# First version of a hand-synchronised two-phase kernel: grouped conv, FFN with mixed LoRA, and residual

A Trainium2 kernel in raw Bass, reviewed for correctness before it was run.

## The reference

~~~python
import numpy as np
import jax
import jax.numpy as jnp
def _softmax(x, axis=-1):
    return jax.nn.softmax(x, axis=axis)
def _gelu(x):
    return jax.nn.gelu(x, approximate=True)
def _silu(x):
    return jax.nn.silu(x)
def _sigmoid(x):
    return jax.nn.sigmoid(x)
def _layernorm(x, axis=-1, eps=1e-05):
    m = jnp.mean(x, axis=axis, keepdims=True)
    v = jnp.var(x, axis=axis, keepdims=True)
    return (x - m) / jnp.sqrt(v + eps)
def _scatter_add(tgt, idx, src, axis=0):
    return tgt.at[idx].add(src)
def _segment_sum(src, seg, n):
    return jax.ops.segment_sum(src, seg, n)
kernel_name = 'mk_adaln_ffn_d1_seqx_r2_ff45a4'
def setup_inputs(seed: int=0):
    np.random.seed(seed)
    _w = jnp.asarray
    def _rec_inputs():
        import jax
        import jax.numpy as jnp
        _rk = jax.random.key(seed)
        x = -0.000125 + 0.9999 * jax.random.normal(jax.random.fold_in(_rk, 1), (32, 128, 2048), jnp.float32)
        _lenS = 128 - jax.random.randint(jax.random.fold_in(_rk, 7), (32,), 0, max(1, 128 // 4) + 1, jnp.int32)
        _lenS2 = 128 - jax.random.randint(jax.random.fold_in(_rk, 8), (32,), 0, max(1, 128 // 4) + 1, jnp.int32)
        cond_128 = 0.0061147 + 1.02565 * jax.random.normal(jax.random.fold_in(_rk, 11), (32, 128), jnp.float32)
        fside_S_0 = -0.022604 + 0.987366 * jax.random.normal(jax.random.fold_in(_rk, 12), (128,), jnp.float32)
        return (x, cond_128, fside_S_0)
    x, cond_128, fside_S_0 = _rec_inputs()
    def _L0_cond_setup():
        import jax, jax.numpy as jnp
        import numpy as np
        from jax import lax
        N, C_IN, L = (32, 128, 2048)
        C_OUT, K, GROUPS = (128, 9, 4)
        C_DIM, PAD, STRIDE = (128, 4, 1)
        key = jax.random.key(seed)
        k1, k2, k3, k4, k5 = jax.random.split(key, 5)
        x = jax.random.normal(k1, (N, C_IN, L), dtype=jnp.float32)
        c = jax.random.normal(k2, (N, C_DIM), dtype=jnp.float32)
        weight = jax.random.normal(k3, (C_OUT, C_IN // GROUPS, K), dtype=jnp.float32)
        c_weight = jax.random.normal(k4, (C_OUT, C_DIM), dtype=jnp.float32)
        bias = jax.random.normal(k5, (C_OUT,), dtype=jnp.float32)
        return {'x': x, 'c': c, 'weight': weight, 'c_weight': c_weight, 'bias': bias}
    _L0_cond_all = _L0_cond_setup()
    _L0_cond_in = {k: v for k, v in _L0_cond_all.items() if k in ('weight', 'c_weight')}
    del _L0_cond_all
    def _L0_ffn_setup():
        import jax, jax.numpy as jnp
        import numpy as np
        B, T, D_IN, D_OUT = (8, 1024, 2048, 2048)
        N_LORAS, RANK = (16, 32)
        SCALING = 1.0
        key = jax.random.key(seed)
        ks = jax.random.split(key, 8)
        std = 1.0 / D_IN ** 0.5
        x = jax.random.normal(ks[0], (B, T, D_IN), dtype=jnp.float32)
        idx = jax.random.randint(ks[1], (B,), 0, N_LORAS)
        gate = jax.nn.one_hot(idx, N_LORAS, dtype=jnp.float32)
        kernel = jax.random.normal(ks[2], (D_IN, D_OUT), dtype=jnp.float32) * std
        bias = jnp.zeros((D_OUT,), dtype=jnp.float32)
        lora_A = jax.random.normal(ks[3], (N_LORAS, RANK, D_IN), dtype=jnp.float32) * std
        lora_B = jax.random.normal(ks[4], (N_LORAS, D_OUT, RANK), dtype=jnp.float32) * 0.01
        lora_A_shared = jax.random.normal(ks[5], (RANK, D_IN), dtype=jnp.float32) * std
        lora_B_shared = jax.random.normal(ks[6], (D_OUT, RANK), dtype=jnp.float32) * 0.01
        return {'x': x, 'gate': gate, 'kernel': kernel, 'bias': bias, 'lora_A': lora_A, 'lora_B': lora_B, 'lora_A_shared': lora_A_shared, 'lora_B_shared': lora_B_shared}
    _L0_ffn_all = _L0_ffn_setup()
    _L0_ffn_in = {k: v for k, v in _L0_ffn_all.items() if k in ('gate', 'kernel', 'bias', 'lora_A', 'lora_B', 'lora_A_shared', 'lora_B_shared')}
    del _L0_ffn_all
    return {'x': x, 'cond_128': cond_128, 'fside_S_0': fside_S_0, 'L0_cond_weight': _L0_cond_in['weight'], 'L0_cond_c_weight': _L0_cond_in['c_weight'], 'L0_ffn_gate': _L0_ffn_in['gate'], 'L0_ffn_kernel': _L0_ffn_in['kernel'], 'L0_ffn_bias': _L0_ffn_in['bias'], 'L0_ffn_lora_A': _L0_ffn_in['lora_A'], 'L0_ffn_lora_B': _L0_ffn_in['lora_B'], 'L0_ffn_lora_A_shared': _L0_ffn_in['lora_A_shared'], 'L0_ffn_lora_B_shared': _L0_ffn_in['lora_B_shared']}
def reference(x, cond_128, fside_S_0, L0_cond_weight, L0_cond_c_weight, L0_ffn_gate, L0_ffn_kernel, L0_ffn_bias, L0_ffn_lora_A, L0_ffn_lora_B, L0_ffn_lora_A_shared, L0_ffn_lora_B_shared):
    import jax
    import jax.numpy as jnp
    def _L0_cond_ref(x, c, weight, c_weight, bias):
        import jax, jax.numpy as jnp
        import numpy as np
        from jax import lax
        N, C_IN, L = (32, 128, 2048)
        C_OUT, K, GROUPS = (128, 9, 4)
        C_DIM, PAD, STRIDE = (128, 4, 1)
        out = lax.conv_general_dilated(x, weight, window_strides=(STRIDE,), padding=[(PAD, PAD)], dimension_numbers=('NCH', 'OIH', 'NCH'), feature_group_count=GROUPS)
        ctx = jnp.einsum('nd,od->no', c, c_weight)
        out = out + ctx[:, :, None] + bias[None, :, None]
        return out
    def _L0_ffn_ref(x, gate, kernel, bias, lora_A, lora_B, lora_A_shared, lora_B_shared):
        import jax, jax.numpy as jnp
        import numpy as np
        B, T, D_IN, D_OUT = (8, 1024, 2048, 2048)
        N_LORAS, RANK = (16, 32)
        SCALING = 1.0
        base_out = jnp.matmul(x, kernel) + bias
        b = gate.shape[0]
        x_flat = x.reshape(b, -1, x.shape[-1])
        A_eff = jnp.einsum('bn,nri->bri', gate, lora_A)
        B_eff = jnp.einsum('bn,nor->bor', gate, lora_B)
        Ax = jnp.einsum('bri,bti->btr', A_eff, x_flat)
        delta_flat = jnp.einsum('bor,btr->bto', B_eff, Ax)
        Ax_s = jnp.einsum('ri,bti->btr', lora_A_shared, x_flat)
        delta_flat = delta_flat + jnp.einsum('or,btr->bto', lora_B_shared, Ax_s)
        delta = delta_flat.reshape(x.shape[:-1] + (kernel.shape[-1],))
        return base_out + (SCALING * delta).astype(base_out.dtype)
    x = x + _L0_ffn_ref(_L0_cond_ref(x, cond_128, L0_cond_weight, L0_cond_c_weight, fside_S_0), L0_ffn_gate, L0_ffn_kernel, L0_ffn_bias, L0_ffn_lora_A, L0_ffn_lora_B, L0_ffn_lora_A_shared, L0_ffn_lora_B_shared)
    return x
_drawn_inputs = setup_inputs
def setup_inputs(seed=0):
    import zlib
    import numpy as np
    out = dict(_drawn_inputs(seed))
    spreads = {'L0_ffn_bias': (0.0, 0.8)}
    factors = {}
    for name, (base, spread) in spreads.items():
        noise = np.random.default_rng([zlib.crc32(name.encode()), seed]).standard_normal(out[name].shape)
        drawn = base * np.exp(spread * noise) if base else spread * noise
        out[name] = jnp.asarray(drawn.astype(out[name].dtype))
    for name, factor in factors.items():
        out[name] = (out[name] * factor).astype(out[name].dtype)
    return out
~~~

## The kernel

A first version; none has passed the check yet.

The kernel runs the grouped conv as a four-way polyphase matmul, turns its output on the PE, and feeds it to the FFN product. Float32r hi/lo splits stand in for fp32. W does not fit whole, so the contraction runs in two halves of 1024, and phase 1 reloads the partial output and partial LoRA projection from DRAM. Gate-mixed A and B matrices are built once in a setup section. Bias and LoRA enter phase 1 as one 65-row matmul against `b_mat`, whose last row meets a row of ones in `ax`.

~~~python
from contextlib import ExitStack
import concourse.bass as bass
from concourse import mybir
F32 = mybir.dt.float32
F32R = mybir.dt.float32r
ALU = mybir.AluOpType
AX_X = mybir.AxisListType.X
P = 128
NS, CH, L = 32, 128, 2048
GR, TAPS, PAD = 4, 9, 4
GC = CH // GR
S4 = 4
HALF = L // 2
NQ = HALF // S4
QC = NQ // P
NCH = HALF // P
XW = HALF + PAD
XQ = NQ + 2
MB = L // 512
NB, RANK, NL = 8, 32, 16
SPB = NS // NB
R2 = 2 * RANK
TILES = 2 * NS
def build(nc, x, cond, conv_bias, conv_w, c_weight, gate, W, ffn_bias, lora_A, lora_B, lora_As, lora_Bs, out):
    mixed_A = nc.dram_tensor("mixed_A", (2, P, NCH, NB * RANK), F32, kind="Internal").ap()
    shared_A = nc.dram_tensor("shared_A", (P, 2 * NCH, RANK), F32, kind="Internal").ap()
    mixed_B = nc.dram_tensor("mixed_B", (NB * RANK, L), F32, kind="Internal").ap()
    shared_B = nc.dram_tensor("shared_B", (RANK, L), F32, kind="Internal").ap()
    partial_ax = nc.dram_tensor("partial_ax", (NS, R2, P), F32, kind="Internal").ap()
    with ExitStack() as ctx:
        def sb(name, shape, dt=F32):
            return ctx.enter_context(nc.sbuf_tensor(name, shape, dt))
        def sem(name):
            return ctx.enter_context(nc.semaphore(name))
        w_hi = sb("w_hi", [P, NCH, L], F32R)
        w_lo = sb("w_lo", [P, NCH, L], F32R)
        y_t = sb("y_t", [P, NCH, 2, P], F32R)
        stage = sb("stage", [P, 2, L])
        x_raw = sb("x_raw", [P, 4, XW])
        cv_xq = sb("cv_xq", [P, GR * NQ + GR * XQ])
        x_hi = sb("x_hi", [P, GR, XQ], F32R)
        x_lo = sb("x_lo", [P, GR, XQ], F32R)
        cw_hi = sb("cw_hi", [P, 3, GR, P], F32R)
        cw_lo = sb("cw_lo", [P, 3, GR, P], F32R)
        b_mat = sb("b_mat", [P, L])
        w_raw = sb("w_raw", [P, L])
        a_raw = sb("a_raw", [P, NCH, R2])
        a_parts = sb("a_parts", [P, NCH, 2 * R2], F32R)
        ident = sb("ident", [P, P])
        ax_tmp = sb("ax_tmp", [R2, 2 * P])
        ax = sb("ax", [P, P])
        ax_prev = sb("ax_prev", [R2, P])
        ctx_bias = sb("ctx_bias", [P, NS, GR])
        bias_col = sb("bias_col", [P, GR])
        gate_sb = sb("gate_sb", [NB, NL])
        rep = sb("rep", [P, RANK])
        gate_col = sb("gate_col", [P, NL // 4 * NB])
        acc = ctx.enter_context(nc.psum_tensor("acc", [P, MB, 512], F32))
        cps = ctx.enter_context(nc.psum_tensor("cps", [P, GR, 512], F32))
        conv_out = cv_xq[:, 0:GR * NQ].rearrange("p (g q) -> p g q", g=GR)
        x_quads = cv_xq[:, GR * NQ:].rearrange("p (g q) -> p g q", g=GR)
        w_stage = [w_raw, b_mat]
        x_flat = x_raw[:].rearrange("p s w -> p (s w)")
        y_f32 = y_t[:].bitcast(F32)
        y_hi_out = y_t[:, :, 0, :].rearrange("p k (g o) -> p g k o", g=GR)
        y_lo_out = y_t[:, :, 1, :].rearrange("p k (g o) -> p g k o", g=GR)
        y_hi_in = y_f32[:, :, 0, :].rearrange("p k (g o) -> p g k o", g=GR)
        turned = cps[:, :, NQ:2 * NQ].rearrange("p g (k o) -> p g k o", o=GC)
        W_v = W.rearrange("(h c q s) m -> h c s q m", h=2, c=QC, s=S4)
        wpad = cv_xq[:, 0:15 * GC].rearrange("p (k i) -> p k i", i=GC)
        cwT4 = cv_xq[:, 480:992]
        condT = cv_xq[:, 992:1024]
        bt = cv_xq[:, 0:1024]
        a_stage = cv_xq[:, 0:1024]
        G = cv_xq[:, 1024:2048]
        wraw = b_mat[:, 0:GC * TAPS].rearrange("p (i k) -> p k i", k=TAPS)
        cw_raw = b_mat[:, 288:416]
        cond_raw = b_mat[0:NS, 416:544]
        gate_exp = a_raw[0:NB].rearrange("p a b -> p (a b)")
        b_stage = a_raw[:].rearrange("p a b -> p (a b)")
        loraA_buf = [stage[:, 0, :], stage[:, 1, :], x_flat[:, 0:2048], x_flat[:, 2048:4096]]
        loraB_buf = [loraA_buf[1], loraA_buf[2], loraA_buf[3], loraA_buf[0]]
        As_raw = stage[0:RANK, 0, :]
        Bs_raw = stage[:, 1, 0:512]
        Bs_out = stage[:, 1, 512:1024]
        as_stage = cv_xq[:, 0:512]
        small_in = sem("small_in")
        la_raw_in = [sem(f"la_raw_in{i}") for i in range(4)]
        lb_raw_in = [sem(f"lb_raw_in{i}") for i in range(4)]
        as_raw_in = sem("as_raw_in")
        bs_raw_in = sem("bs_raw_in")
        id_ready = sem("id_ready")
        wpad_zero = sem("wpad_zero")
        wpad_ready = sem("wpad_ready")
        gexp_ready = sem("gexp_ready")
        rep_ready = sem("rep_ready")
        cwt_done = sem("cwt_done")
        ctxt_done = sem("ctxt_done")
        ctxt_ready = sem("ctxt_ready")
        gcol_done = sem("gcol_done")
        gcol_ready = sem("gcol_ready")
        ctx_done = sem("ctx_done")
        ctx_ready = sem("ctx_ready")
        g_ready = sem("g_ready")
        cw_hi_ready = sem("cw_hi_ready")
        cw_lo_ready = sem("cw_lo_ready")
        amix_done = sem("amix_done")
        amix_copied = sem("amix_copied")
        amix_out = sem("amix_out")
        as_done = sem("as_done")
        as_copied = sem("as_copied")
        as_out = sem("as_out")
        bt_done = sem("bt_done")
        bt_ready = sem("bt_ready")
        bmix_done = sem("bmix_done")
        bmix_copied = sem("bmix_copied")
        bmix_out = sem("bmix_out")
        bs_done = sem("bs_done")
        bs_copied = sem("bs_copied")
        bs_out = sem("bs_out")
        edge_zero = sem("edge_zero")
        w_in = [sem("w_in0"), sem("w_in1")]
        w_hi_ready = sem("w_hi_ready")
        w_lo_ready = sem("w_lo_ready")
        w_chunk_used = sem("w_chunk_used")
        x_in = [sem(f"x_in{i}") for i in range(4)]
        xq_act = sem("xq_act")
        xq_dve = sem("xq_dve")
        x_hi_ready = sem("x_hi_ready")
        x_lo_ready = sem("x_lo_ready")
        conv_done = sem("conv_done")
        conv_copied = sem("conv_copied")
        turn_done = sem("turn_done")
        y_hi_ready = sem("y_hi_ready")
        y_lo_ready = sem("y_lo_ready")
        a_in = sem("a_in")
        as_in = sem("as_in")
        a_hi_ready = sem("a_hi_ready")
        a_lo_ready = sem("a_lo_ready")
        ax_done = sem("ax_done")
        ax_upper = sem("ax_upper")
        ax_sum = sem("ax_sum")
        ax_ready = sem("ax_ready")
        ax_stored = sem("ax_stored")
        axp_in = sem("axp_in")
        bs_in = sem("bs_in")
        b_in = sem("b_in")
        ffn_done = sem("ffn_done")
        out_dve = sem("out_dve")
        out_act = sem("out_act")
        stored = [sem("stored0"), sem("stored1")]
        part_in = [sem("part_in0"), sem("part_in1")]
        pre_added = sem("pre_added")
        def phases(eng, step):
            for ph in range(2):
                with eng.Fori(0, NB - 1) as i:
                    for j in range(SPB):
                        step(i, ph, j)
                for j in range(SPB):
                    step(NB - 1, ph, j)
        def load_x(eng, n, ph, slot):
            src = x[n][:, 0:XW] if ph == 0 else x[n][:, L - XW:L]
            eng.dma_start(x_raw[:, slot, :], src).then_inc(x_in[slot], 16)
        block = ctx.enter_context(nc.Block())
        @block.sync
        def _(sp):
            sp.dma_start(b_mat[:, 0:GC * TAPS], conv_w.rearrange("o i k -> o (i k)")).then_inc(small_in, 16)
            sp.dma_start(cw_raw, c_weight).then_inc(small_in, 16)
            sp.dma_start(cond_raw, cond).then_inc(small_in, 16)
            sp.dma_start(gate_sb[:], gate).then_inc(small_in, 16)
            with nc.allow_non_contiguous_dma(reason="128 bias values, one per partition"):
                for s in range(S4):
                    sp.dma_start(bias_col[s * GC:(s + 1) * GC, :],
                                 conv_bias.rearrange("(g o) -> o g", g=GR)).then_inc(small_in, 16)
            for k in range(4):
                sp.dma_start(loraA_buf[k], lora_A[4 * k:4 * k + 4].rearrange("n r l -> (n r) l")).then_inc(la_raw_in[k], 16)
            for k in range(4):
                sp.wait_ge(amix_copied, k + 1)
                sp.dma_start(mixed_A[k // 2, :, 4 * (k % 2):4 * (k % 2) + 4, :],
                             a_stage.rearrange("p (k n) -> p k n", k=4)).then_inc(amix_out, 16)
                if k == 3:
                    sp.dma_start(As_raw, lora_As).then_inc(as_raw_in, 16)
            def load_lora_B(k):
                for m in range(4):
                    sp.dma_start(loraB_buf[k][:, 512 * m:512 * m + 512].rearrange("p (n r) -> p n r", r=RANK),
                                 lora_B[:, (4 * k + m) * P:(4 * k + m + 1) * P, :].rearrange("n p r -> p n r")
                                 ).then_inc(lb_raw_in[k], 16)
            for k in range(3):
                load_lora_B(k)
            sp.wait_ge(as_done, 1)
            load_lora_B(3)
            sp.wait_ge(as_copied, 1)
            sp.dma_start(shared_A, as_stage.rearrange("p (k r) -> p k r", r=RANK)).then_inc(as_out, 16)
            for k in range(8):
                sp.wait_ge(bmix_copied, k + 1)
                sp.dma_start(mixed_B.rearrange("(t p) m -> p t m", p=P)[:, :, 256 * k:256 * k + 256],
                             b_stage.rearrange("p (t m) -> p t m", t=2)).then_inc(bmix_out, 16)
                if k == 1:
                    sp.dma_start(Bs_raw.rearrange("p (k r) -> p k r", r=RANK),
                                 lora_Bs.rearrange("(k p) r -> p k r", p=P)).then_inc(bs_raw_in, 16)
                if k == 3:
                    load_x(sp, 0, 0, 0)
                if k == 5:
                    load_x(sp, 1, 0, 1)
                    load_x(sp, 2, 0, 2)
            sp.wait_ge(bs_copied, 1)
            for k in range(4):
                sp.dma_start(shared_B.rearrange("r (j k m) -> k r j m", k=4, m=P)[k],
                             Bs_out[k * RANK:(k + 1) * RANK].rearrange("r (j m) -> r j m", m=P)).then_inc(bs_out, 16)
            sp.wait_ge(amix_out, 64)
            sp.wait_ge(as_out, 16)
            sp.wait_ge(bmix_out, 128)
            sp.dma_start(a_raw[:, :, RANK:R2], shared_A[:, 0:NCH, :]).then_inc(as_in, 16)
            sp.dma_start(a_raw[:, :, 0:RANK], mixed_A[0, :, :, 0:RANK]).then_inc(a_in, 16)
            def step(i, ph, j):
                t = 32 * ph + 4 * i + j
                n = 4 * i + j
                last = type(i) is int
                sp.wait_ge(out_dve, t)
                if not (last and j >= 1):
                    load_x(sp, n + 3, ph, (j + 3) % 4)
                elif ph == 0:
                    load_x(sp, j - 1, 1, (j + 3) % 4)
                if ph == 1 and not (last and j == 3):
                    sp.wait_ge(stored[(j + 1) % 2], 16 * (16 * ph + 2 * i + (j + 1) // 2))
                    sp.dma_start(stage[:, (j + 1) % 2, :], out[n + 1]).then_inc(part_in[(j + 1) % 2], 16)
                if ph == 0:
                    sp.wait_ge(ax_ready, t + 1)
                    sp.dma_start(partial_ax[n], ax[0:R2, :]).then_inc(ax_stored, 16)
                elif not (last and j == 3):
                    sp.wait_ge(ax_ready, t + 1)
                    sp.dma_start(ax_prev[:], partial_ax[n + 1]).then_inc(axp_in, 16)
                if ph == 1 and j == 0:
                    sp.dma_start(b_mat[0:RANK, :], mixed_B.rearrange("(b r) m -> b r m", r=RANK)[i]).then_inc(b_in, 16)
                if j == 0 and not (last and ph == 1):
                    sp.wait_ge(a_lo_ready, 8 * ph + i + 1)
                    if last:
                        sp.dma_start(a_raw[:, :, RANK:R2], shared_A[:, NCH:2 * NCH, :]).then_inc(as_in, 16)
                        sp.dma_start(a_raw[:, :, 0:RANK], mixed_A[1, :, :, 0:RANK]).then_inc(a_in, 16)
                    else:
                        sp.dma_start(a_raw[:, :, 0:RANK],
                                     mixed_A[ph].rearrange("p k (b r) -> b p k r", r=RANK)[i + 1]).then_inc(a_in, 16)
                sp.wait_ge(out_dve, t + 1)
                if ph == 0:
                    sp.wait_ge(out_act, t + 1)
                sp.dma_start(out[n], stage[:, j % 2, :]).then_inc(stored[j % 2], 16)
                if ph == 0 and last and j == 3:
                    sp.wait_ge(stored[0], 16 * 16)
                    sp.dma_start(stage[:, 0, :], out[0]).then_inc(part_in[0], 16)
                    sp.wait_ge(ax_stored, 16 * NS)
                    sp.dma_start(ax_prev[:], partial_ax[0]).then_inc(axp_in, 16)
                    sp.wait_ge(w_lo_ready, 2 * NCH)
                    sp.wait_ge(bs_out, 64)
                    sp.dma_start(b_mat[RANK:R2, :], shared_B).then_inc(bs_in, 16)
                    sp.dma_start(b_mat[R2:R2 + 1, :], ffn_bias.rearrange("(a m) -> a m", a=1)).then_inc(bs_in, 16)
            phases(sp, step)
            sp.wait_ge(stored[0], 16 * NS)
            sp.wait_ge(stored[1], 16 * NS)
        @block.gpsimd
        def _(pool):
            nc.gpsimd.memset(ident[:], 0.0).then_inc(id_ready, 1)
            pool.wait_ge(id_ready, 1)
            nc.gpsimd.affine_select(out=ident[:], in_=ident[:], compare_op=ALU.not_equal, fill=1.0, base=0,
                                    pattern=[[-1, P]], channel_multiplier=1).then_inc(id_ready, 1)
            nc.gpsimd.memset(ax[R2:R2 + 1, :], 1.0).then_inc(id_ready, 1)
            def step(i, ph, j):
                t = 4 * i + j
                pool.wait_ge(x_in[j], 16 * (8 + i + 1))
                pool.wait_ge(part_in[j % 2], 16 * (2 * i + j // 2 + 1))
                nc.gpsimd.tensor_tensor(stage[:, j % 2, HALF:L], stage[:, j % 2, HALF:L],
                                        x_raw[:, j, PAD:XW], ALU.add).then_inc(pre_added, 1)
            with pool.Fori(0, NB) as i:
                for j in range(SPB):
                    step(i, 1, j)
        @block.scalar
        def _(act):
            def load_w(k):
                if k >= 2:
                    act.wait_ge(w_lo_ready, k - 1)
                act.dma_start(w_stage[k % 2][:], W_v[k // NCH, k % NCH // S4, k % S4]).then_inc(w_in[k % 2], 16)
            def split_w(k):
                act.wait_ge(w_in[k % 2], 16 * (k // 2 + 1))
                if k == 2 * NCH - 1:
                    act.wait_ge(ffn_done, NS)
                elif k >= NCH:
                    act.wait_ge(w_chunk_used, k % NCH + 1)
                nc.scalar.copy(w_hi[:, k % NCH, :], w_stage[k % 2][:]).then_inc(w_hi_ready, 1)
            def x_rearrange(slot, in_value, t_plus_1, ph, first=False):
                act.wait_ge(x_in[slot], in_value)
                if not first:
                    act.wait_ge(x_lo_ready, t_plus_1 - 1)
                else:
                    act.wait_ge(edge_zero, 1)
                for g in range(2):
                    for r in range(S4):
                        ins = nc.scalar.copy(x_quads[r * GC:(r + 1) * GC, g, 1 - ph:1 - ph + NQ + 1],
                                             x_raw[g * GC:(g + 1) * GC, slot, r:XW:S4])
                ins.then_inc(xq_act, 1)
            def x_split(t_plus_1, first=False):
                act.wait_ge(xq_act, t_plus_1)
                act.wait_ge(xq_dve, t_plus_1)
                if not first:
                    act.wait_ge(conv_done, t_plus_1 - 1)
                nc.scalar.copy(x_hi[:], x_quads).then_inc(x_hi_ready, 1)
            def y_split(t_plus_1):
                act.wait_ge(turn_done, t_plus_1)
                nc.scalar.copy(y_hi_out, turned).then_inc(y_hi_ready, 1)
            def a_split(k_plus_1, as_value):
                act.wait_ge(a_in, 16 * k_plus_1)
                act.wait_ge(as_in, as_value)
                nc.scalar.copy(a_parts[:, :, 0:R2], a_raw[:]).then_inc(a_hi_ready, 1)
            load_w(0)
            act.wait_ge(cwt_done, 1)
            for d in range(3):
                ins = nc.scalar.copy(cw_hi[:, d].rearrange("p g (s o) -> p s g o", s=S4),
                                     cps[:, d, :].rearrange("p (s g o) -> p s g o", s=S4, g=GR))
            ins.then_inc(cw_hi_ready, 1)
            act.wait_ge(ctxt_done, 1)
            load_w(1)
            for k in range(NCH):
                split_w(k)
                if k + 2 < NCH:
                    load_w(k + 2)
            for k in range(8):
                act.wait_ge(bt_done, k + 1)
                if k == 0:
                    act.wait_ge(amix_out, 64)
                    act.wait_ge(as_out, 16)
                else:
                    act.wait_ge(bmix_done, k)
                nc.scalar.copy(bt, acc[:, 0:2, :].rearrange("p a n -> p (a n)")).then_inc(bt_ready, 1)
            x_rearrange(0, 16, 1, 0, first=True)
            x_split(1, first=True)
            x_rearrange(1, 16, 2, 0)
            x_split(2)
            y_split(1)
            a_split(1, 16)
            def step(i, ph, j):
                t = 32 * ph + 4 * i + j
                last = type(i) is int
                act.wait_ge(ax_done, t + 1)
                act.wait_ge(ax_ready, t)
                nc.scalar.copy(ax_tmp[:], cps[R2:P, 0, NQ:2 * NQ]).then_inc(ax_upper, 1)
                if ph == 0 and last and j == 2:
                    load_w(NCH)
                    load_w(NCH + 1)
                more = not (ph == 1 and last)
                if more or j < 2:
                    nph = 1 if last and j >= 2 else ph
                    x_rearrange((j + 2) % 4, 16 * (8 * ph + i + (j + 2) // 4 + 1), t + 3, nph)
                    x_split(t + 3)
                if j == 3 and more:
                    a_split(8 * ph + i + 2, 32 if last or ph == 1 else 16)
                if ph == 0 and last and j == 3:
                    for k in range(NCH, 2 * NCH):
                        split_w(k)
                        if k + 2 < 2 * NCH:
                            load_w(k + 2)
                if ph == 0:
                    act.wait_ge(ffn_done, t + 1)
                    act.wait_ge(stored[j % 2], 16 * (2 * i + j // 2))
                    nc.scalar.copy(stage[:, j % 2, HALF:L], acc[:, 2:4, :].rearrange("p a n -> p (a n)")
                                   ).then_inc(out_act, 1)
                if more or j < 3:
                    y_split(t + 2)
            phases(act, step)
        @block.vector
        def _(dve):
            V = nc.vector
            def split_w(k):
                dve.wait_ge(w_hi_ready, k + 1)
                V.tensor_tensor(w_lo[:, k % NCH, :], w_stage[k % 2][:], w_hi[:, k % NCH, :].bitcast(F32),
                                ALU.subtract).then_inc(w_lo_ready, 1)
            def x_rearrange(slot, in_value, t_plus_1, ph, first=False):
                dve.wait_ge(x_in[slot], in_value)
                if not first:
                    dve.wait_ge(x_hi_ready, t_plus_1 - 1)
                    dve.wait_ge(x_lo_ready, t_plus_1 - 1)
                for g in range(2, GR):
                    for r in range(S4):
                        ins = V.tensor_copy(x_quads[r * GC:(r + 1) * GC, g, 1 - ph:1 - ph + NQ + 1],
                                            x_raw[g * GC:(g + 1) * GC, slot, r:XW:S4])
                ins.then_inc(xq_dve, 1)
            def x_split(t_plus_1):
                dve.wait_ge(xq_dve, t_plus_1)
                dve.wait_ge(x_hi_ready, t_plus_1)
                V.tensor_tensor(x_lo[:], x_quads, x_hi[:].bitcast(F32), ALU.subtract).then_inc(x_lo_ready, 1)
            def conv_copy(n, t_plus_1):
                dve.wait_ge(conv_done, t_plus_1)
                bias = ctx_bias[:, n, :].unsqueeze(2).to_broadcast([P, GR, NQ])
                V.tensor_tensor(conv_out, cps[:, :, 0:NQ], bias, ALU.add).then_inc(conv_copied, 1)
            def y_split(t_plus_1):
                dve.wait_ge(y_hi_ready, t_plus_1)
                V.tensor_tensor(y_lo_out, turned, y_hi_in, ALU.subtract).then_inc(y_lo_ready, 1)
            def a_split(k_plus_1):
                dve.wait_ge(a_hi_ready, k_plus_1)
                V.tensor_tensor(a_parts[:, :, R2:2 * R2], a_raw[:], a_parts[:, :, 0:R2].bitcast(F32),
                                ALU.subtract).then_inc(a_lo_ready, 1)
            V.memset(wpad, 0.0).then_inc(wpad_zero, 1)
            dve.wait_ge(small_in, 16 * 8)
            dve.wait_ge(wpad_zero, 1)
            V.tensor_copy(wpad[:, 3:3 + TAPS, :], wraw).then_inc(wpad_ready, 1)
            V.tensor_copy(gate_exp.rearrange("b (n r) -> b n r", r=RANK),
                          gate_sb[:].unsqueeze(2).to_broadcast([NB, NL, RANK])).then_inc(gexp_ready, 1)
            dve.wait_ge(id_ready, 2)
            V.tensor_reduce(rep[:], ident[:].rearrange("p (a r) -> p r a", r=RANK), AX_X, ALU.add).then_inc(rep_ready, 1)
            dve.wait_ge(ctxt_done, 1)
            V.tensor_copy(cwT4.rearrange("p (g s o) -> p g s o", g=GR, s=S4),
                          acc[:, 0, 0:CH].rearrange("p (g o) -> p g o", g=GR).unsqueeze(2).to_broadcast([P, GR, S4, GC])
                          ).then_inc(ctxt_ready, 1)
            V.tensor_copy(condT, acc[:, 0, CH:CH + NS]).then_inc(ctxt_ready, 1)
            dve.wait_ge(gcol_done, 1)
            V.tensor_copy(gate_col[:], acc[:, 1, 0:32]).then_inc(gcol_ready, 1)
            dve.wait_ge(gcol_ready, 1)
            dve.wait_ge(rep_ready, 1)
            V.tensor_tensor(G.rearrange("p (c r) -> p c r", r=RANK),
                            gate_col[:].unsqueeze(2).to_broadcast([P, 32, RANK]),
                            rep[:].unsqueeze(1).to_broadcast([P, 32, RANK]), ALU.mult).then_inc(g_ready, 1)
            dve.wait_ge(ctx_done, 1)
            V.tensor_tensor(ctx_bias[:].rearrange("p n g -> p g n"),
                            acc[:, 2, 0:P].rearrange("p (g n) -> p g n", g=GR),
                            bias_col[:].unsqueeze(2).to_broadcast([P, GR, NS]), ALU.add).then_inc(ctx_ready, 1)
            dve.wait_ge(cw_hi_ready, 1)
            for d in range(3):
                ins = V.tensor_tensor(cw_lo[:, d].rearrange("p g (s o) -> p s g o", s=S4),
                                      cps[:, d, :].rearrange("p (s g o) -> p s g o", s=S4, g=GR),
                                      cw_hi[:, d].bitcast(F32).rearrange("p g (s o) -> p s g o", s=S4), ALU.subtract)
            ins.then_inc(cw_lo_ready, 1)
            for k in range(4):
                split_w(k)
            for k in range(4):
                dve.wait_ge(amix_done, k + 1)
                if k:
                    dve.wait_ge(amix_out, 16 * k)
                else:
                    dve.wait_ge(ctx_done, 1)
                V.tensor_copy(a_stage, cps[:, 2 * (k % 2):2 * (k % 2) + 2, :].rearrange("p a n -> p (a n)")
                              ).then_inc(amix_copied, 1)
                split_w(4 + k)
            dve.wait_ge(as_done, 1)
            dve.wait_ge(amix_out, 64)
            V.tensor_copy(as_stage, acc[:, 3, :]).then_inc(as_copied, 1)
            for k in range(8):
                dve.wait_ge(bmix_done, k + 1)
                if k:
                    dve.wait_ge(bmix_out, 16 * k)
                V.tensor_copy(b_stage, cps[:, k % 2, :]).then_inc(bmix_copied, 1)
            dve.wait_ge(bs_done, 1)
            V.tensor_copy(Bs_out, acc[:, 2, :]).then_inc(bs_copied, 1)
            V.memset(x_quads[:, :, 0:1], 0.0).then_inc(edge_zero, 1)
            x_rearrange(0, 16, 1, 0, first=True)
            dve.wait_ge(edge_zero, 1)
            x_split(1)
            x_rearrange(1, 16, 2, 0)
            dve.wait_ge(conv_done, 1)
            x_split(2)
            conv_copy(0, 1)
            y_split(1)
            a_split(1)
            def step(i, ph, j):
                t = 32 * ph + 4 * i + j
                n = 4 * i + j
                last = type(i) is int
                more = not (ph == 1 and last)
                if more or j < 3:
                    conv_copy((n + 1) if not (last and j == 3) else 0, t + 2)
                dve.wait_ge(ax_upper, t + 1)
                V.tensor_tensor(ax_tmp[:], cps[0:R2, 0, NQ:2 * NQ], ax_tmp[:], ALU.add).then_inc(ax_sum, 1)
                dve.wait_ge(ax_sum, t + 1 if ph == 0 else NS + 2 * n + 1)
                if ph == 0:
                    dve.wait_ge(ax_stored, 16 * t)
                    V.tensor_tensor(ax[0:R2, :], ax_tmp[:, 0:P], ax_tmp[:, P:2 * P], ALU.add).then_inc(ax_ready, 1)
                else:
                    V.tensor_tensor(ax_tmp[:, 0:P], ax_tmp[:, 0:P], ax_tmp[:, P:2 * P], ALU.add).then_inc(ax_sum, 1)
                    dve.wait_ge(axp_in, 16 * (4 * i + j + 1))
                    dve.wait_ge(ax_stored, 16 * NS)
                    dve.wait_ge(ax_sum, NS + 2 * (4 * i + j) + 2)
                    V.tensor_tensor(ax[0:R2, :], ax_tmp[:, 0:P], ax_prev[:], ALU.add).then_inc(ax_ready, 1)
                if more or j < 2:
                    nph = 1 if last and j >= 2 else ph
                    if ph == 0 and last and j == 2:
                        dve.wait_ge(x_hi_ready, t + 2)
                        dve.wait_ge(x_lo_ready, t + 2)
                        V.memset(x_quads[:, :, XQ - 1:XQ], 0.0).then_inc(edge_zero, 1)
                    x_rearrange((j + 2) % 4, 16 * (8 * ph + i + (j + 2) // 4 + 1), t + 3, nph)
                    if ph == 0 and last and j == 2:
                        dve.wait_ge(edge_zero, 2)
                    x_split(t + 3)
                if j == 3 and more:
                    a_split(8 * ph + i + 2)
                if ph == 0 and last and j == 3:
                    for k in range(NCH, 2 * NCH):
                        split_w(k)
                dve.wait_ge(ffn_done, t + 1)
                if ph == 0:
                    dve.wait_ge(stored[j % 2], 16 * (2 * i + j // 2))
                    V.tensor_tensor(stage[:, j % 2, 0:HALF], acc[:, 0:2, :].rearrange("p a n -> p (a n)"),
                                    x_raw[:, j, 0:HALF], ALU.add).then_inc(out_dve, 1)
                else:
                    dve.wait_ge(pre_added, 4 * i + j + 1)
                    V.tensor_tensor(stage[:, j % 2, :], acc[:].rearrange("p a n -> p (a n)"), stage[:, j % 2, :],
                                    ALU.add).then_inc(out_dve, 1)
                if more or j < 3:
                    y_split(t + 2)
            phases(dve, step)
        @block.tensor
        def _(pe):
            T = nc.tensor
            def conv(t_plus_1):
                pe.wait_ge(x_lo_ready, t_plus_1)
                for g in range(GR):
                    n = 0
                    for d in range(3):
                        for wt, xt in ((cw_hi, x_hi), (cw_hi, x_lo), (cw_lo, x_hi)):
                            ins = T.matmul(cps[:, g, 0:NQ], wt[:, d, g, :], xt[:, g, d:d + NQ],
                                           start=(n == 0), stop=(n == 8))
                            n += 1
                ins.then_inc(conv_done, 1)
            def turn(t_plus_1):
                pe.wait_ge(conv_copied, t_plus_1)
                for g in range(GR):
                    for c in range(QC):
                        ins = T.transpose(cps[:, g, NQ + c * P:NQ + (c + 1) * P], conv_out[:, g, c * P:(c + 1) * P],
                                          ident[:])
                ins.then_inc(turn_done, 1)
            pe.wait_ge(id_ready, 2)
            pe.wait_ge(wpad_ready, 1)
            wp = wpad.rearrange("p k i -> p (k i)")
            for d in range(3):
                for s in range(S4):
                    k0 = (4 * d + 3 - s) * GC
                    ins = T.transpose(cps[:, d, s * P:(s + 1) * P], wp[:, k0:k0 + P], ident[:])
            ins.then_inc(cwt_done, 1)
            pe.wait_ge(small_in, 16 * 8)
            T.transpose(acc[:, 0, 0:CH], cw_raw, ident[:])
            T.transpose(acc[:, 0, CH:CH + NS], cond_raw, ident[0:NS, 0:NS]).then_inc(ctxt_done, 1)
            pe.wait_ge(gexp_ready, 1)
            for k in range(4):
                ins = T.matmul(acc[:, 1, k * NB:(k + 1) * NB], gate_exp[:, k * P:(k + 1) * P], ident[0:NB, 0:NB],
                               start=True, stop=True)
            ins.then_inc(gcol_done, 1)
            pe.wait_ge(ctxt_ready, 2)
            for g in range(GR):
                ins = T.matmul(acc[:, 2, g * NS:(g + 1) * NS], cwT4[:, g * P:(g + 1) * P], condT, start=True, stop=True)
            ins.then_inc(ctx_done, 1)
            pe.wait_ge(g_ready, 1)
            pe.wait_ge(cw_lo_ready, 1)
            for k in range(4):
                pe.wait_ge(la_raw_in[k], 16)
            for k in range(4):
                if k >= 2:
                    pe.wait_ge(amix_copied, k - 1)
                for c in range(4):
                    ch = 4 * k + c
                    l0 = ch // S4 * 512 + ch % S4
                    dst = cps[:, 2 * (k % 2) + c // 2, (c % 2) * 256:(c % 2) * 256 + 256]
                    for b in range(4):
                        ins = T.matmul(dst, loraA_buf[b][:, l0:l0 + 509:S4], G[:, b * 256:(b + 1) * 256],
                                       start=(b == 0), stop=(b == 3))
                ins.then_inc(amix_done, 1)
            pe.wait_ge(as_raw_in, 16)
            for ch in range(2 * NCH):
                l0 = ch // S4 * 512 + ch % S4
                ins = T.transpose(acc[:, 3, ch * RANK:(ch + 1) * RANK], As_raw[:, l0:l0 + 509:S4], ident[0:RANK, 0:RANK])
            ins.then_inc(as_done, 1)
            pe.wait_ge(amix_copied, 4)
            for k in range(8):
                pe.wait_ge(lb_raw_in[k // 2], 64)
                if k:
                    pe.wait_ge(bt_ready, k)
                else:
                    pe.wait_ge(gcol_ready, 1)
                for b in range(4):
                    for m in range(2):
                        raw = loraB_buf[k // 2][:, (2 * (k % 2) + m) * 512 + b * P:(2 * (k % 2) + m) * 512 + (b + 1) * P]
                        col = b * 256 + m * P
                        ins = T.transpose(acc[:, col // 512, col % 512:col % 512 + P], raw, ident[:])
                ins.then_inc(bt_done, 1)
                pe.wait_ge(bt_ready, k + 1)
                if k >= 2:
                    pe.wait_ge(bmix_copied, k - 1)
                for h in range(2):
                    for b in range(4):
                        ins = T.matmul(cps[:, k % 2, h * 256:(h + 1) * 256], G[:, b * 256 + h * P:b * 256 + (h + 1) * P],
                                       bt[:, b * 256:(b + 1) * 256], start=(b == 0), stop=(b == 3))
                ins.then_inc(bmix_done, 1)
            pe.wait_ge(bs_raw_in, 16)
            for k in range(4):
                ins = T.transpose(acc[:, 2, k * P:(k + 1) * P], Bs_raw[:, k * P:(k + 1) * P], ident[:])
            ins.then_inc(bs_done, 1)
            pe.wait_ge(bmix_copied, 8)
            conv(1)
            turn(1)
            conv(2)
            def step(i, ph, j):
                t = 32 * ph + 4 * i + j
                last = type(i) is int
                more = not (ph == 1 and last)
                if j == 0:
                    pe.wait_ge(a_lo_ready, 8 * ph + i + 1)
                pe.wait_ge(y_lo_ready, t + 1)
                for ch in range(NCH):
                    ins = T.matmul(cps[:, 0, NQ:2 * NQ], a_parts[:, ch, :], y_t[:, ch].rearrange("p h r -> p (h r)"),
                                   start=(ch == 0), stop=(ch == NCH - 1))
                ins.then_inc(ax_done, 1)
                pe.wait_ge(out_dve, t)
                if ph == 0:
                    pe.wait_ge(out_act, t)
                elif j == 0:
                    pe.wait_ge(out_act, NS)
                for ch in range(NCH):
                    if j == 0:
                        pe.wait_ge(w_lo_ready, NCH * ph + ch + 1)
                    for part, wt in ((0, w_hi), (0, w_lo), (1, w_hi)):
                        for m in range(MB):
                            ins = T.matmul(acc[:, m, :], y_t[:, ch, part, :], wt[:, ch, m * 512:(m + 1) * 512],
                                           start=(ch == 0 and part == 0 and wt is w_hi),
                                           stop=(ph == 0 and ch == NCH - 1 and part == 1))
                    if ph == 0 and last and j == 3:
                        if ch < NCH - 1:
                            ins.then_inc(w_chunk_used, 1)
                if ph == 0:
                    ins.then_inc(ffn_done, 1)
                else:
                    pe.wait_ge(ax_ready, t + 1)
                    if j == 0:
                        pe.wait_ge(bs_in, 32)
                        pe.wait_ge(b_in, 16 * (i + 1))
                    for m in range(MB):
                        ins = T.matmul(acc[:, m, :], ax[0:R2 + 1, :], b_mat[0:R2 + 1, m * 512:(m + 1) * 512],
                                       start=False, stop=True)
                    ins.then_inc(ffn_done, 1)
                if more or j < 3:
                    pe.wait_ge(ax_ready, t + 1)
                    turn(t + 2)
                if more or j < 2:
                    conv(t + 3)
            phases(pe, step)
INPUTS = ["x", "cond_128", "fside_S_0", "L0_cond_weight", "L0_cond_c_weight", "L0_ffn_gate", "L0_ffn_kernel",
          "L0_ffn_bias", "L0_ffn_lora_A", "L0_ffn_lora_B", "L0_ffn_lora_A_shared", "L0_ffn_lora_B_shared"]
def kernel(**inputs):
    import numpy as np
    import concourse.bacc as bacc
    from concourse.bass_utils import run_bass_kernel_spmd
    nc = bacc.Bacc("TRN2", target_bir_lowering=False, num_devices=1, dynamic_dma_scratch_size=1024)
    arrays, aps = {}, []
    for name in INPUTS:
        a = np.ascontiguousarray(inputs[name])
        arrays[f"in_{name}"] = a
        aps.append(nc.dram_tensor(f"in_{name}", a.shape, mybir.dt.from_np(a.dtype), kind="ExternalInput").ap())
    out = nc.dram_tensor("out", (NS, CH, L), F32, kind="ExternalOutput").ap()
    build(nc, *aps, out)
    r = run_bass_kernel_spmd(nc, [arrays], core_ids=[0])
    return r.results[0]["out"]
~~~

## The check

The check is the build for the chip, then a run in the instruction-level simulator with its race detector on. The run must end, and the outputs must be finite and agree with the reference within bounds. The ways it can end:

A. it passes
B. a data race: two accesses to the same memory (SBUF, PSUM or DRAM) that nothing orders, a PSUM bank conflict among them
C. a semaphore race: a wait that different increments can meet, or an increment or clear that is not ordered with a wait and can change what the wait sees
D. deadlock or hang: instructions wait on each other for ever, whether the build finds the cycle, the simulator stops, or the run times out
E. NaN or inf turns up in an output or on the way
F. wrong values: finite, but they differ from the reference by more than the check allows
G. a read of memory that was never written or still holds another tile's data, or an access out of bounds
H. the build refuses the kernel: no space, an operand or instruction that the hardware rules do not allow, or a check of the builder such as low-precision accumulation
I. the chip stops the program with an error

## The review, before the run

**Layouts, checked and sound.**
- Conv tap index is k = 4d + r − s, stored at k+3. The transpose that reaches highest (d = 2, s = 0) reads columns 352..480 of `wpad`, which has 15·32 = 480.
- `x_raw[..., r:XW:S4]` gives 257 elements. They fill quads 1..257 in phase 0 and 0..256 in phase 1, and the remaining edge column is zeroed.
- `y_t` chunk (c, s) matches `W_v`. `G`, `mixed_A`, `mixed_B` and `shared_B` index consistently.

**Space.** The SBUF tensors total about 226,800 bytes per partition. That fits 224 KiB less the 1 KiB scratch, but only just. PSUM uses all eight banks. No DVE instruction takes two PSUM inputs.

**Counts, checked.**
- `x_in[slot]` reaches 16·16, and the waits `16*(8*ph+i+(j+2)//4+1)` match.
- The `stored` formula gives the earlier stores of each parity.
- `ax_sum` is 32 in phase 0, then two per step.
- `a_in`, `axp_in`, `part_in`, `w_in` and `w_chunk_used` (seven, plus `ffn_done` for chunk 15) agree.
- `small_in`, `lb_raw_in` and `bs_in`, each shared by several DMAs, are waited at their full totals: `small_in` 128, `lb_raw_in` 64, `bs_in` 32.
- No wait cycle was found, including the W reload at t = 31.

**Buffers, checked.**
- `x_hi`/`x_lo`, `conv_out`, `y_t`, `acc`, `a_parts` and `ax_tmp` each have a closed chain from last reader to next writer.
- The lora buffers aliased onto `stage` and `x_raw` are released by `amix_copied`, `as_done` and `bmix_copied`.
- Accumulation groups in one bank are opened one after another, so no start flag destroys an open sum.

**Doubt 1: shared banks of `cps`.** Conv output uses `cps[:, g, 0:NQ]`, and the turned data uses `cps[:, :, NQ:2*NQ]` of the same four banks.
- PE runs `conv(1)`, `turn(1)`, `conv(2)`. `conv(2)` waits only on `x_lo_ready` 2, which DVE raises before `conv_copy(0, 1)`.
- ACT `y_split(1)` waits only on `turn_done` 1. So PE writes the lower halves of banks 0–3 while ACT, then DVE, read the upper halves.
- Every step repeats this with `turn(t + 2)`, `conv(t + 3)`. DVE `conv_copy(t + 2)` also reads bank 0 while PE writes the ax product there.
- The bytes are disjoint. The Trainium skill's PSUM page says collisions go by bank and 32-partition quadrant, reads included, and must be guarded at that grain. Nothing orders these accesses.

**Doubt 2: `Bs_out` in `stage[:, 1, 512:1024]`.**
- Four DMAs to `shared_B` read it and increment `bs_out`. The only wait is `sp.wait_ge(bs_out, 64)`, at t = 31.
- At t = 1 DVE writes `stage[:, j % 2, 0:HALF]`, columns 0..1023 of slot 1. It has waited on `ffn_done` 2 and on `stored[1]` ≥ 0, which is empty.
- Later SP loads are consumed in between. The skill's DMA page says DMAs on one queue do not complete in order, so they prove nothing. This is a read against an overwrite with no ordering.

**Doubt 3: the ones row.**
- `nc.gpsimd.memset(ax[R2:R2 + 1, :], 1.0)` raises `id_ready` to 3, but PE and DVE wait only for 2.
- PE first reads `ax[0:R2 + 1, :]` at t = 32. No path from Pool reaches it: the first `pre_added` is consumed after `ffn_done` 33. Timing makes the value right, but no semaphore orders it.

**Uninitialised reads and numerics.** Every row of `ax`, `b_mat` and `x_quads` is written before use. The hi·hi, hi·lo and lo·hi products keep near-fp32 accuracy, and the gate mixing and bias are fp32.

**Least trusted place.** The `cps` sharing between `conv`, `turn` and `y_split`, closely followed by the missing early wait on `bs_out`. All three doubts are unordered accesses. The remaining build risk is the tight SBUF total and float32r operand rules.

Chances: A 8%, B 73%, C 4%, D 3%, E 1%, F 3%, G 1%, H 6%, I 1%.

Forecast: B

## The result

The version failed with a data race.

~~~text
RaceCondition: Serialization hazard (Pool instruction with Q7 core 4 writing SBUF partitions 64-79 then Pool instruction with Q7 core 0 writing SBUF partitions 64-79): the earlier instruction is Pool instruction #7 and engine Pool is only synchronized with Pool instructions through #5 when the current instruction issues; two Q7 cores both reading, or both writing, the same 16 SBUF partitions at the same time can corrupt data and hang the Pool engine (seen on trn2 hardware). Make the Pool engine wait for the earlier instruction's completion before it issues the current one.
Earlier instruction:
I-444 :  PL TensorScalarAffineSelect out=[dt.float32@ident_set:[[128, 128], [1, 128]]] in=[R[Pool_val_1065353216_445], dt.float32@ident_set:[[128, 128], [1, 128]]] base=0 pattern=[[-1, 128]] channel_multiplier=1 compare_op=AluOpType.not_equal fill_value=nan  update:S[id_ready]++1
Current instruction:
I-447 :  PL Memset out=[dt.float32@ax_set+8192:[[128, 1], [1, 128]]] mode=Const constant=1065353216  update:S[id_ready]++1
~~~

## The repair

A later version passed the same check. Against the failing version:

~~~diff
--- before.py
+++ after.py
@@ -56,7 +56,7 @@
         rep = sb("rep", [P, RANK])
         gate_col = sb("gate_col", [P, NL // 4 * NB])
         acc = ctx.enter_context(nc.psum_tensor("acc", [P, MB, 512], F32))
-        cps = ctx.enter_context(nc.psum_tensor("cps", [P, GR, 512], F32))
+        cps = ctx.enter_context(nc.psum_tensor("cps", [P, 4, 512], F32))
         conv_out = cv_xq[:, 0:GR * NQ].rearrange("p (g q) -> p g q", g=GR)
         x_quads = cv_xq[:, GR * NQ:].rearrange("p (g q) -> p g q", g=GR)
         w_stage = [w_raw, b_mat]
@@ -65,7 +65,10 @@
         y_hi_out = y_t[:, :, 0, :].rearrange("p k (g o) -> p g k o", g=GR)
         y_lo_out = y_t[:, :, 1, :].rearrange("p k (g o) -> p g k o", g=GR)
         y_hi_in = y_f32[:, :, 0, :].rearrange("p k (g o) -> p g k o", g=GR)
-        turned = cps[:, :, NQ:2 * NQ].rearrange("p g (k o) -> p g k o", o=GC)
+        conv_ps = cps[:, 0:2, :].rearrange("p a (g q) -> p (a g) q", q=NQ)
+        turn_ps = cps[:, 2:4, :].rearrange("p a (g k) -> p (a g) k", k=NQ)
+        turned = turn_ps.rearrange("p g (k o) -> p g k o", o=GC)
+        ax_ps = cps[:, 2, 0:2 * P]
         W_v = W.rearrange("(h c q s) m -> h c s q m", h=2, c=QC, s=S4)
         wpad = cv_xq[:, 0:15 * GC].rearrange("p (k i) -> p k i", i=GC)
         cwT4 = cv_xq[:, 480:992]
@@ -216,20 +219,20 @@
                 t = 32 * ph + 4 * i + j
                 n = 4 * i + j
                 last = type(i) is int
+                if ph == 1 and not (last and j == 3):
+                    sp.wait_ge(stored[(j + 1) % 2], 16 * (16 * ph + 2 * i + (j + 1) // 2))
                 sp.wait_ge(out_dve, t)
                 if not (last and j >= 1):
                     load_x(sp, n + 3, ph, (j + 3) % 4)
                 elif ph == 0:
                     load_x(sp, j - 1, 1, (j + 3) % 4)
-                if ph == 1 and not (last and j == 3):
-                    sp.wait_ge(stored[(j + 1) % 2], 16 * (16 * ph + 2 * i + (j + 1) // 2))
-                    sp.dma_start(stage[:, (j + 1) % 2, :], out[n + 1]).then_inc(part_in[(j + 1) % 2], 16)
                 if ph == 0:
                     sp.wait_ge(ax_ready, t + 1)
                     sp.dma_start(partial_ax[n], ax[0:R2, :]).then_inc(ax_stored, 16)
                 elif not (last and j == 3):
                     sp.wait_ge(ax_ready, t + 1)
                     sp.dma_start(ax_prev[:], partial_ax[n + 1]).then_inc(axp_in, 16)
+                    sp.dma_start(stage[:, (j + 1) % 2, :], out[n + 1]).then_inc(part_in[(j + 1) % 2], 16)
                 if ph == 1 and j == 0:
                     sp.dma_start(b_mat[0:RANK, :], mixed_B.rearrange("(b r) m -> b r m", r=RANK)[i]).then_inc(b_in, 16)
                 if j == 0 and not (last and ph == 1):
@@ -262,7 +265,9 @@
             pool.wait_ge(id_ready, 1)
             nc.gpsimd.affine_select(out=ident[:], in_=ident[:], compare_op=ALU.not_equal, fill=1.0, base=0,
                                     pattern=[[-1, P]], channel_multiplier=1).then_inc(id_ready, 1)
+            pool.wait_ge(id_ready, 2)
             nc.gpsimd.memset(ax[R2:R2 + 1, :], 1.0).then_inc(id_ready, 1)
+            pool.wait_ge(id_ready, 3)
             def step(i, ph, j):
                 t = 4 * i + j
                 pool.wait_ge(x_in[j], 16 * (8 + i + 1))
@@ -340,7 +345,7 @@
                 last = type(i) is int
                 act.wait_ge(ax_done, t + 1)
                 act.wait_ge(ax_ready, t)
-                nc.scalar.copy(ax_tmp[:], cps[R2:P, 0, NQ:2 * NQ]).then_inc(ax_upper, 1)
+                nc.scalar.copy(ax_tmp[:], ax_ps[R2:P, :]).then_inc(ax_upper, 1)
                 if ph == 0 and last and j == 2:
                     load_w(NCH)
                     load_w(NCH + 1)
@@ -388,7 +393,7 @@
             def conv_copy(n, t_plus_1):
                 dve.wait_ge(conv_done, t_plus_1)
                 bias = ctx_bias[:, n, :].unsqueeze(2).to_broadcast([P, GR, NQ])
-                V.tensor_tensor(conv_out, cps[:, :, 0:NQ], bias, ALU.add).then_inc(conv_copied, 1)
+                V.tensor_tensor(conv_out, conv_ps, bias, ALU.add).then_inc(conv_copied, 1)
             def y_split(t_plus_1):
                 dve.wait_ge(y_hi_ready, t_plus_1)
                 V.tensor_tensor(y_lo_out, turned, y_hi_in, ALU.subtract).then_inc(y_lo_ready, 1)
@@ -465,7 +470,7 @@
                 if more or j < 3:
                     conv_copy((n + 1) if not (last and j == 3) else 0, t + 2)
                 dve.wait_ge(ax_upper, t + 1)
-                V.tensor_tensor(ax_tmp[:], cps[0:R2, 0, NQ:2 * NQ], ax_tmp[:], ALU.add).then_inc(ax_sum, 1)
+                V.tensor_tensor(ax_tmp[:], ax_ps[0:R2, :], ax_tmp[:], ALU.add).then_inc(ax_sum, 1)
                 dve.wait_ge(ax_sum, t + 1 if ph == 0 else NS + 2 * n + 1)
                 if ph == 0:
                     dve.wait_ge(ax_stored, 16 * t)
@@ -512,7 +517,7 @@
                     n = 0
                     for d in range(3):
                         for wt, xt in ((cw_hi, x_hi), (cw_hi, x_lo), (cw_lo, x_hi)):
-                            ins = T.matmul(cps[:, g, 0:NQ], wt[:, d, g, :], xt[:, g, d:d + NQ],
+                            ins = T.matmul(conv_ps[:, g, :], wt[:, d, g, :], xt[:, g, d:d + NQ],
                                            start=(n == 0), stop=(n == 8))
                             n += 1
                 ins.then_inc(conv_done, 1)
@@ -520,10 +525,10 @@
                 pe.wait_ge(conv_copied, t_plus_1)
                 for g in range(GR):
                     for c in range(QC):
-                        ins = T.transpose(cps[:, g, NQ + c * P:NQ + (c + 1) * P], conv_out[:, g, c * P:(c + 1) * P],
+                        ins = T.transpose(turn_ps[:, g, c * P:(c + 1) * P], conv_out[:, g, c * P:(c + 1) * P],
                                           ident[:])
                 ins.then_inc(turn_done, 1)
-            pe.wait_ge(id_ready, 2)
+            pe.wait_ge(id_ready, 3)
             pe.wait_ge(wpad_ready, 1)
             wp = wpad.rearrange("p k i -> p (k i)")
             for d in range(3):
@@ -600,7 +605,7 @@
                     pe.wait_ge(a_lo_ready, 8 * ph + i + 1)
                 pe.wait_ge(y_lo_ready, t + 1)
                 for ch in range(NCH):
-                    ins = T.matmul(cps[:, 0, NQ:2 * NQ], a_parts[:, ch, :], y_t[:, ch].rearrange("p h r -> p (h r)"),
+                    ins = T.matmul(ax_ps, a_parts[:, ch, :], y_t[:, ch].rearrange("p h r -> p (h r)"),
                                    start=(ch == 0), stop=(ch == NCH - 1))
                 ins.then_inc(ax_done, 1)
                 pe.wait_ge(out_dve, t)
~~~

## Which parts matter

Each of these was run through the same check:

- only the part of the repair at lines 233 to 266 (from `if ph == 1 and j == 0:`) of the failing version: failed with a data race ("PsumBankConflict: PSUM bank conflict (core 0): Activation READ(cps) and the earlier PE WRITE(cps) both use PSUM bank 4, partitions 0-31, and nothing orders them: the earlier instruction is PE instruction #287 and engine Activation is only synchronized with PE instructions through #278. Two engines may not access one 2048-byte PSUM bank within the same 32-partition quadrant at the same time, reads included and whether or not their bytes overlap (here partitions 0-127 on PE and 0-127 on Activation): the bank is one single-ported RAM per partition and the h")
- the repair without its part at lines 219 to 226 (from `sp.wait_ge(out_dve, t)`) of the failing version: failed with a data race ("RaceCondition: Single-core race (core 0) / WRITE(stage) without proper synchronization with prior op WRITE(stage) that updates part_in1 to 16, but this WRITE only waited on part_in1 >= 0. Both are SDMA packets (numbered per (queue, engine) ring, over the whole run, in the order their producers registered them): prior is packets on HWDGE queue of SP (qSPDynamicHW) engines 0,1,2,3,4,5,6,7,8,9,10,11,12,13,14,15 (#162 on engine 0); current is packets on HWDGE queue of SP (qSPDynamicHW) engines 0,1,2,3,4,5,6,7,8,9,10,11,12,13,14,15 (#164 on engine 0): same ri")
- the repair without its part at lines 343 to 391 (from `nc.scalar.copy(ax_tmp[:], cps[R2:P, 0, NQ:2 * NQ]).then_inc(ax_upper, `) of the failing version: failed with a data race ("PsumBankConflict: PSUM bank conflict (core 0): DVE READ(cps) and the earlier PE WRITE(cps) both use PSUM bank 6, partitions 0-31, and nothing orders them: the earlier instruction is PE instruction #322 and engine DVE is only synchronized with PE instructions through #314. Two engines may not access one 2048-byte PSUM bank within the same 32-partition quadrant at the same time, reads included and whether or not their bytes overlap (here partitions 0-127 on PE and 0-127 on DVE): the bank is one single-ported RAM per partition and the hardware does not arbi")
- the repair without its part at lines 468 to 515 (from `V.tensor_tensor(ax_tmp[:], cps[0:R2, 0, NQ:2 * NQ], ax_tmp[:], ALU.add`) of the failing version: failed with a data race ("PsumBankConflict: PSUM bank conflict (core 0): PE WRITE(cps) and the earlier Activation READ(cps) both use PSUM bank 6, partitions 0-31, and nothing orders them: the earlier instruction is Activation instruction #46 and engine PE is only synchronized with Activation instructions through #45. Two engines may not access one 2048-byte PSUM bank within the same 32-partition quadrant at the same time, reads included and whether or not their bytes overlap (here partitions 0-127 on Activation and 0-127 on PE): the bank is one single-ported RAM per partition and")
- the repair without its part at lines 523 to 603 (from `ins = T.transpose(cps[:, g, NQ + c * P:NQ + (c + 1) * P], conv_out[:, `) of the failing version: failed with a data race ("PsumBankConflict: PSUM bank conflict (core 0): DVE READ(cps) and the earlier PE WRITE(cps) both use PSUM bank 4, partitions 0-31, and nothing orders them: the earlier instruction is PE instruction #322 and engine DVE is only synchronized with PE instructions through #314. Two engines may not access one 2048-byte PSUM bank within the same 32-partition quadrant at the same time, reads included and whether or not their bytes overlap (here partitions 0-127 on PE and 0-127 on DVE): the bank is one single-ported RAM per partition and the hardware does not arbi")
- only the part of the repair at lines 59 to 68 (from `cps = ctx.enter_context(nc.psum_tensor("cps", [P, GR, 512], F32))`) of the failing version: failed with a data race, as before

## Why

**The reported fault** is in the Pool setup:

- `pool.wait_ge(id_ready, 1)` waits for the first `memset` of `ident`.
- `affine_select` then writes `ident` on all 128 partitions and raises `id_ready`.
- `nc.gpsimd.memset(ax[R2:R2 + 1, :], 1.0)` follows with no wait.

`R2` is 64, so the last instruction writes one row on partition 64; the printed offset `ax_set+8192` is 64·128 elements. By the message, core 4 does partitions 64-79 of `affine_select`, while core 0 does the one-row memset that starts there. The two cores then write the same 16 partitions. Pool is synchronised only through #5, which fits the first `memset`, while `affine_select` is #7. The bytes do not overlap (`ident` and `ax`); the rule goes by core and partition group.

**The cure** is the inserted `pool.wait_ge(id_ready, 2)`. It makes Pool wait for `affine_select` to complete, as the message asks, so it is real ordering. The run of only the part at lines 233 to 266, which holds this wait, no longer reports the hazard. The `pool.wait_ge(id_ready, 3)` after the memset orders it before the loop's `tensor_tensor`; its own need was not run.

**A second fault lay behind the first.** That same run stops on a PSUM bank conflict at bank 4, PE #287 against Activation. Counting PE instructions:

- transposes, gate matmuls and context matmuls: 12 + 2 + 4 + 4 = 22
- A mix 64, `As` 16, B part 128, `Bs` 4: 234
- `conv(1)` 36: 270
- `turn(1)` 8: 278

So #279 to #287 are the nine matmuls of `conv(2)` for g = 0. Activation is synchronised through #278, the end of `turn(1)`, which is what `y_split(1)` waits for. It reads the upper half of the bank while PE writes the lower half.

The repair puts conv output in `cps[:, 0:2]` (`conv_ps`) and turned data in `cps[:, 2:4]` (`turn_ps`), with the ax product over the first turned group (`ax_ps`). That is also a cure. `conv` no longer shares a bank with `turned`, and the ax product no longer shares one with `conv_copy`. Reuse of bank 6 is ordered by `y_lo_ready` before the ax product and `ax_ready` before the next `turn`.

**The other leave-out runs** at 343 to 391, 468 to 515 and 523 to 603 each mix old and new addresses. They show that the move must be made everywhere at once, not three further faults. In two of them PE #322 is the last of the eight ax matmuls at t = 0 (278 + 36 + 8), against `conv_copy` synchronised only through `conv_done` 2 (#314).

**The run without lines 219 to 226** is an artefact of the cut. Those lines delete the old `stage` load, while the new one belongs to the other part. With both present, `stage[:, 1]` is loaded twice at t = 32 with only the `ax_prev` load between, which fits packets #162 and #164. It does not show that the old order was a race.

**No effect:** `[P, 4, 512]` for `[P, GR, 512]`, since `GR` is 4. Lines 59 to 68 alone, which also redefine `turned`, leave the Pool gap open and fail as before.

**Not settled:**

- Whether moving the `stage` load, or PE's wait at 3, was needed. Without lines 523 to 603 PE's wait is 2 again, but that run stops at t = 0, before the ones row is read.
- The Pool waits and the PSUM move together, without the `stage` move: not run.

## On a chip

By the tool's message, two Q7 cores writing the same 16 partitions can corrupt data and hang the Pool engine, "seen on trn2 hardware", so it is more than a checker rule. The Trainium skill's GPSIMD Engine Reference supports the premise that consecutive Pool instructions do not synchronise the cores, but the harm of two writers, and core 0 serving a one-row instruction at partition 64, rest on the message alone: the page gives partitions 64-79 to core 4. How often these two short instructions would overlap on a chip is not shown.

## The review in hindsight

The letter was right, but the first place reported was not among its doubts. The review stopped at the very instruction in Doubt 3: it quotes the `ax` memset and then notes that "PE and DVE wait only for 2". It looked at the reader on another engine and says nothing of the order among the Pool instructions themselves. The three Pool lines show the gap: one wait at 1, then two instructions with no wait between them, both touching partition 64, the second starting there.

Doubt 1 was sound. The partial run confirms it to the instruction: `conv(2)` against `y_split(1)` in bank 4. The step that found it was to compare which semaphores each side had waited for, bank by bank rather than byte by byte.

Doubt 2 was not borne out. The passing version still has only the late `bs_out` wait. "so they prove nothing" goes too far. A completion increment lands after every earlier write from its SDMA engine. By their shapes the `shared_B` stores and the later `a_raw` loads use all 16 engines, and `a_split(1)` waits for those loads before t = 1. That explains the pass by reading; no run isolates it.

Doubt 3's own claim, PE reading the ones row unordered, is not settled by any run.

## What to carry to other kernels

Between two Pool instructions with no wait, list the partitions each one touches and where each starts. An instruction that starts at a higher partition may be served by other Q7 cores, and disjoint tensors do not help. Check PSUM by bank and quadrant, not by bytes: data for different pipeline stages in the two halves of one bank needs an order between engines or separate banks. When a run leaves out part of a repair, first check whether the cut leaves a transfer doubled or addresses mixed.
